# A change to a kernel

A Trainium2 kernel in raw Bass. Each change is traced through the code before it is run; then its result is given, and at the end why.

## The inputs

From the reference program:

~~~python
kernel_name = 'mk_flamingo_gated_d2_seqx_r8_f4e8b2'
~~~

The reference program's inputs, by name, type and shape:

~~~text
x: float32 [4, 256, 256]
ctx_2048: float32 [4, 256, 256]
mask_BxS2_bk0: bool [4, 256]
g_xattn: float32 [2]
g_ffn: float32 [2]
L0_ffn_gate_w: float32 [256, 8]
L0_ffn_w1: float32 [8, 256, 896]
L0_ffn_w2: float32 [8, 896, 256]
L0_ffn_w3: float32 [8, 256, 896]
L1_xattn_norm_w: float32 [256]
L1_xattn_wq: float32 [256, 256]
L1_xattn_wk: float32 [256, 256]
L1_xattn_wv: float32 [256, 256]
L1_xattn_wo: float32 [256, 256]
L1_xattn_wg: float32 [256, 256]
L1_ffn_A: float32 [64, 16, 256]
L1_ffn_B: float32 [64, 256, 16]
L1_ffn_W: float32 [256, 256]
L1_ffn_bias: float32 [256]
~~~

## The kernel

This version passes the check below. Parts that the changes do not touch are left out, as marked.

~~~python
from contextlib import ExitStack
import concourse.bass as bass
from concourse import mybir
from concourse.alu_op_type import AluOpType as ALU
ACT = mybir.ActivationFunctionType
F32 = mybir.dt.float32
F32R = mybir.dt.float32r
BF16 = mybir.dt.bfloat16
I32 = mybir.dt.int32
U32 = mybir.dt.uint32
U8 = mybir.dt.uint8
AX_X = mybir.AxisListType.X
RMAX = bass.bass_isa.ReduceOp.max
P = 128
B, S, D = 4, 256, 256
T = B * S // P
TB = S // P
KD = D // P
FP8_MAX, ACT_EPS, W_EPS = 448.0, 1e-4, 1e-6
LN_EPS, RMS_EPS = 1e-5, 1e-6
E_N, M_F, TOPK = 8, 896, 2
MH = M_F // 2
JF = M_F // P
# ... lines 24 to 33 left out
FIRST, OTHERS = range(TB), range(TB, T)
CHUNKS = [range(0, 2), range(2, 4), range(4, 8)]
X2_BANK = [6, 2]
X3_BANK, Q_BANK = [0, 2, 0], [4, 6, 2]
WE = 2 * KD * M_F + JF * D
WP = WE // W_PIECES
RAW, SLOTS_T = 3, 4
# ... lines 41 to 43 left out
NH, HD = 16, 16
ATT_SCALE = HD ** -0.5
HC = 4
NC = NH // HC
NP = NH // 2
Q_PART = (0, 0, 1)
# ... lines 50 to 54 left out
NA, NR, RTOP = 64, 16, 4
AR = NA * NR
JA = AR // P
def column(e, c):
    return 2 * e + c if c < 2 else 2 * E_N + e
# ... lines 60 to 71 stand in the diff
    out = a["out"]
    ctx = ExitStack()
    with ctx:
        def sb(name, shape, dt=F32):
            return ctx.enter_context(nc.sbuf_tensor(name, shape, dt))
        def sem(name):
            return ctx.enter_context(nc.semaphore(name))
# ... lines 79 to 86 left out
        def float32r(name, at, n):
            return nc.alloc_sbuf_tensor_at(name, [P, n], F32R, offset=W_at + 4 * at)
        ident = sb("ident", [P, P])
# ... lines 90 to 103 left out
        psum = [PS[:, i * BANK:(i + 1) * BANK] for i in range(8)]
        psbf = [x.bitcast(BF16) for x in psum]
        at = [0]
# ... lines 107 to 171 left out
        post = {"slots": [0, (RAW - 1) * WE], "last": [(RAW - 1) * WE, RAW * WE], "highs": [RAW * WE, m_next[0]], "beside": [m_next[0], E_N * WE]}
        def room_at(where, n):
            post[where][0] += n
            assert post[where][0] <= post[where][1]
            return post[where][0] - n
        def room(where, n):
            at = room_at(where, n)
# ... lines 179 to 184 stand in the diff
        q_halves = [q_parts[:, j, :].bitcast(F32).rearrange("p (c t) -> p c t", c=KD) for j in range(2)]
        l1_raw_room = room("last", 3 * KD * D)
        x4_r = float32r("x4T_parts", post["last"][0] - 4 * D, 4 * D)
        l1_raw = l1_raw_room.rearrange("p (w t d) -> p w t d", w=3, t=KD)
        wo_wide_room = room("last", KD * NH * 32)
# ... lines 190 to 194 left out
        Qp = float32r("q_packed", f_at, NP * B * S).rearrange("p (h t) -> p h t", h=NP)
        k_at = post["beside"][0]
        room("beside", NP * B * S)
        Kp = float32r("k_packed", k_at, NP * B * S).rearrange("p (h t) -> p h t", h=NP)
        def rows_of(x, i, first, end):
# ... lines 200 to 218 stand in the diff
        attn = [SCR[:, i * NC * S:(i + 1) * NC * S].rearrange("p (c l) -> p c l", c=NC) for i in range(2)]
        assert 2 * NC * S <= T * D
        x3T = SCR[:, T * D:2 * T * D].rearrange("p (k t) -> p k t", k=KD)
        def f_room(at, n):
            return Qp_room[:, at:at + n]
# ... lines 224 to 229 left out
        uT, uT_whole, uT_lo = (x.rearrange("p (j s) -> p j s", j=JA) for x in (uT_flat, uT_whole_flat, uT_lo_flat))
        norm2 = f_room(7 * AR, NA)
        f_top, unrouted = f_room(7 * AR + 64, 8), f_room(7 * AR + 256, NA)
        routes = [f_room(7 * AR + 96 + i * NA, NA) for i in range(2)]
        v_sum = [f_room(7 * AR + 224 + i * NR, NR) for i in range(2)]
# ... lines 235 to 241 stand in the diff
        HALF = NA // 2
        by_row = lambda x: x.rearrange("p (r a) -> p a r", a=NA)
        from_rows = lambda x: x.rearrange("p (a r) -> p a r", r=NR)
        prep_dst = [by_row(aT[:, n // 2, :])[:, (n % 2) * HALF:(n % 2 + 1) * HALF, :] for n in range(4)]
        prep_lo = [by_row(aT_lo[:, n // 2, :])[:, (n % 2) * HALF:(n % 2 + 1) * HALF, :] for n in range(4)]
        prep_view = [from_rows] * 4 + [lambda x: x] * 5
        prep_src.append([w_raw[:, o, k * P:(k + 1) * P] for k in range(KD) for o in range(KD)])
# ... lines 249 to 255 stand in the diff
        rms = small(T)
        root_spare = small(1)
        mx = small(TB * NH).rearrange("p (t h) -> p t h", t=TB)
        mneg = small(TB * NH).rearrange("p (t h) -> p t h", t=TB)
# ... lines 260 to 335 left out
        s_dn = sem("down_step_done")
        s_yTs, s_yp, s_ys = sem("yT_in_sbuf"), sem("y_in_psum"), sem("y_weighed")
        s_ov_index, s_ov_tiles, s_ov_hT, s_ov_hTs, s_ov_steps = (sem(f"overflow_{x}") for x in ("index", "tiles", "hT", "hTs", "steps"))
# ... lines 339 to 346 left out
        s_kv, s_kvc = sem("kv_products_done"), sem("kv_products_copied")
        s_kpart = sem("key_parts_made")
# ... lines 349 to 355 stand in the diff
        s_l1T, s_l1Tc = sem("layer1_weights_transposed"), sem("layer1_transposes_copied")
# ... lines 357 to 363 stand in the diff
        s_spread = sem("spread_made")
        s_sumst, s_sum, s_inv, s_invw = sem("sums_stored"), sem("sums_landed"), sem("inverses_stored"), sem("inverses_spread_in_sbuf")
        s_og = sem("out_gated")
        s_gt, s_gtc = sem("gate_product_done"), sem("gate_done")
        s_prep, s_preph, s_prepc = (sem(f"map_weights_{x}") for x in ("transposed", "high", "low"))
        s_xlo, s_ulo, s_vs = sem("x4T_low_done"), sem("uT_low_done"), sem("routed_sum_done")
        s_biasr, s_uTw = sem("bias_parts_done"), sem("uT_whole_copied")
        s_S, s_mx = sem("scores_done"), sem("score_max_done")
        s_nm, s_nmp, s_nmc, s_nmd = sem("max_parts_done"), sem("max_transposed"), sem("max_copied"), sem("max_rows_landed")
        s_ST, s_pt = sem("scoresT_done"), sem("probs_done")
        s_PV = sem("pv_done")
        s_vw = sem("values_widened")
# ... lines 376 to 384 left out
        def _(sp):
# ... lines 386 to 418 left out
            for e in range(RAW, E_N):
                sp.wait_ge(s_dn, JF * (e - RAW + 1))
# ... lines 421 to 429 left out
            for i in range(2):
                sp.dma_start(rows_of(Kp, i, ROWS_QK, ROWS_S), ROW_d[0:1, :].unsqueeze(1).to_broadcast([1, NP, B * S])).then_inc(s_kp, 16)
                sp.dma_start(rows_of(Kp, i, ROWS_S, ROWS_ST), ROW_d[1:2, :].unsqueeze(1).to_broadcast([2, NP, B * S])).then_inc(s_kp, 16)
            sp.wait_ge(s_dn, JF * (E_N - 2))
# ... lines 434 to 439 stand in the diff
                with sp.Fori(0, NOV) as i:
                    with sp.If(i < n_over):
# ... lines 442 to 452 left out
            for i, tiles in enumerate(CHUNKS):
                t0, t1 = tiles[0], tiles[-1] + 1
# ... lines 455 to 463 stand in the diff
                for n, j in enumerate(Q_PART):
                    for i in range(2):
                        sp.dma_start(rows_of(Qp, i, n * HD, (n + 1) * HD)[:, :, part],
                                     QP_d[j].rearrange("(h i d) t -> i d h t", i=2, d=HD)[i][:, :, part]).then_inc(s_qpk[h], 16)
            def max_rows(b):
                sp.wait_ge(s_nmc, b + 1)
                for j in range(2):
# ... lines 471 to 477 stand in the diff
                             a["L1_ffn_B"][:, j * P:(j + 1) * P, :].rearrange("a p r -> p a r")).then_inc(s_ffb, 16)
            def inverses_through_memory(b):
                sp.wait_ge(s_A, NC * b + NC)
                sp.dma_start(SUM_d.rearrange("(c j) l -> j c l", j=HC), attn[b % 2][HD:P:32, :, :]).then_inc(s_sumst, 16)
                sp.wait_ge(s_sumst, 16 * (b + 1))
                sp.dma_start(sums, SUM_d.rearrange("h (i x) -> (h i) x", x=NH * S // P)).then_inc(s_sum, 16)
                sp.wait_ge(s_r, b + 1)
                sp.dma_start(INV_d.rearrange("h (i x) -> (h i) x", x=NH * S // P), sums).then_inc(s_inv, 16)
                sp.wait_ge(s_inv, 16 * (b + 1))
                for j in range(HC):
# ... lines 488 to 496 stand in the diff
            with sp.Fori(0, T) as t:
                store(t)
            sp.wait_ge(s_out, 16 * T)
        @block.gpsimd
        def _(pool):
# ... lines 502 to 561 left out
            def key_parts(c):
# ... lines 563 to 565 left out
                nc.gpsimd.tensor_tensor(k_low[:, half], k32[:, half], k_high[:, half].bitcast(F32), ALU.subtract).then_inc(s_kpart, 1)
# ... lines 567 to 581 left out
            def widen_values(b):
                nc.gpsimd.tensor_copy(v_wide[:, :, :, 0:HD],
                                      v_rows[:, bass.ds(b * TB * D, TB * D)].rearrange("p (m h d) -> p m h d", m=TB, d=HD)).then_inc(s_vw, 1)
            def prepare():
                pool.wait_ge(s_dn, JF * (E_N - 2))
# ... lines 587 to 591 left out
                nc.gpsimd.affine_select(out=heads, in_=heads, compare_op=ALU.not_equal, fill=1.0,
                                        base=0, pattern=[[-HC, NC], [-1, HC], [0, 32]], channel_multiplier=1).then_inc(s_spread, 1)
# ... lines 594 to 655 left out
            def uT_low(t):
                for h in range(2):
                    pool.wait_ge(s_uTw, 2 * t + h + 1)
                    half = slice(4 * h, 4 * h + 4)
                    nc.gpsimd.tensor_tensor(uT_lo[:, half, :], uT_whole[:, half, :], uT[:, half, :].bitcast(F32), ALU.subtract).then_inc(s_ulo, 1)
# ... lines 661 to 680 left out
        def _(act):
# ... lines 682 to 686 left out
            for n in range(2):
                nc.scalar.activation(kv_wT[:, n, :, :], psum[n].rearrange("p (k c) -> p k c", k=KD), ACT.Copy).then_inc(s_kvTc, 1)
            act.wait_ge(s_kvT, 2)
            for n in range(4):
                nc.scalar.activation(ctxT[:, n // 2, (n % 2) * BANK:(n % 2 + 1) * BANK], psum[2 + n], ACT.Copy).then_inc(s_kvTc, 1)
# ... lines 692 to 695 left out
            for n, bank in enumerate((0, 1, 6, 7)):
                act.wait_ge(s_kv, n + 1)
                nc.scalar.activation(k32[:, n * BANK:(n + 1) * BANK], psum[bank], ACT.Copy).then_inc(s_kvc, 1)
            def split_high(e, n):
                if n == 0:
                    act.wait_ge(s_w[e % RAW], 48 * (e // RAW + 1))
                    if e >= 2:
                        act.wait_ge(s_h3, JF * (e - 1))
                if n == 4 and e >= 2:
                    act.wait_ge(s_dn, JF * (e - 1))
                part = slice(n * WP, (n + 1) * WP)
                nc.scalar.activation(w_hi[e % 2][:, part], wt(e)[:, part], ACT.Copy).then_inc(s_whi, 1)
            act.wait_ge(s_tr, 1)
            for k in range(KD):
                nc.scalar.activation(qxT[:, k, :], psbf[4 + k][:, 0:T * P], ACT.Copy).then_inc(s_trc, 1)
# ... lines 711 to 713 left out
            nc.scalar.activation(qcT[:, 0, :], psbf[2][:, 0:T * P], ACT.Copy).then_inc(s_trc, 1)
# ... lines 715 to 719 left out
            for t in range(T):
                act.wait_ge(s_xa, t + 1)
                for n in range(TB):
                    last = nc.scalar.activation(cs[:, t * D + n * P:t * D + (n + 1) * P], psum[t][:, n * P:(n + 1) * P], ACT.Copy,
                                                scale=coef[:, t, 0, n:n + 1])
                last.then_inc(s_blk, 1)
            root(2, EARLY)
            def copy_values(n):
                act.wait_ge(s_kv, n + 5)
                nc.scalar.activation(v32[:, n * BANK:(n + 1) * BANK], psum[n], ACT.Copy).then_inc(s_kvc, 1)
# ... lines 730 to 733 left out
            for n in range(4):
# ... lines 735 to 737 left out
                nc.scalar.activation(xnT[:, n % 2, (n // 2) * BANK:(n // 2 + 1) * BANK], psum[X2_BANK[n // 2] + n % 2], ACT.Copy).then_inc(s_x2Tc, 1)
# ... lines 739 to 742 left out
            def x_high(e):
                act.wait_ge(s_xTp, e + 1)
                nc.scalar.activation(xT_hi[e % 2], banks(6), ACT.Copy).then_inc(s_xhi, 1)
# ... lines 746 to 750 left out
            def h_high(n):
                act.wait_ge(s_hm, n + 1)
                if n >= SLOTS_T:
                    act.wait_ge(s_dn, n - SLOTS_T + 1)
                nc.scalar.activation(hT_hi[:, n % SLOTS_T, :], h_s[n % 2], ACT.Copy).then_inc(s_hhi, 1)
            def copy_yT(e):
                act.wait_ge(s_dn, JF * (e + 1))
                if e:
                    act.wait_ge(s_yp, e)
                nc.scalar.activation(yT_s[:, :, 0:CAP], banks(4), ACT.Copy).then_inc(s_yTs, 1)
            def weigh_y(e, c):
# ... lines 762 to 765 left out
                nc.scalar.activation(ys[e % 2][0:n, c, :], psum[6 + c // 2][0:n, (c % 2) * D:(c % 2 + 1) * D], ACT.Copy,
                                     scale=slot_gate[0:n, col:col + 1]).then_inc(s_ys, 1)
# ... lines 768 to 791 left out
            with act.If(0 < n_over):
                with act.Fori(0, NOV) as i:
                    with act.If(i < n_over):
                        act.wait_ge(s_xTp, i + E_N + 1)
                        nc.scalar.activation(xoT, psum[6][:, 0:D].rearrange("p (k s) -> p k s", k=KD), ACT.Copy).then_inc(s_xhi, 1)
# ... lines 797 to 800 left out
                        act.wait_ge(s_dn, i + NSTEP + 1)
                        nc.scalar.activation(yo, psum[7][:, 0:D], ACT.Copy, scale=slot_gate[:, bass.ds(i + NCOL, 1)]).then_inc(s_ys, 1)
                act.sem_inc(s_alone, 1)
            nc.scalar.activation(root_spare, eps_ln[:, 0:1], ACT.Sqrt)
# ... lines 805 to 810 stand in the diff
                nc.scalar.activation(rms[:, t], rms[:, t], ACT.Sqrt).then_inc(s_std, 1)
            root(4, FIRST)
            root_rms(5, FIRST)
            for i, tiles in enumerate(CHUNKS):
                at, n = tiles[0] * P, len(tiles) * P
                for k in range(KD):
                    act.wait_ge(s_x3T, 2 * i + k + 1)
                    nc.scalar.activation(x3T[:, k, at:at + n], psum[X3_BANK[i] + k][:, 0:n], ACT.Copy,
                                         scale=nw[:, k:k + 1]).then_inc(s_x3Tc, 1)
# ... lines 820 to 822 left out
                for c in range(KD):
                    act.wait_ge(s_q, 2 * i + c + 1)
                    nc.scalar.activation(q_parts[:, 0, c * B * S + at:c * B * S + at + n], psum[Q_BANK[i] + c][:, 0:n], ACT.Copy, scale=ATT_SCALE).then_inc(s_qh, 1)
# ... lines 826 to 829 left out
            for n in range(2):
                nc.scalar.activation(wo_wT[:, 2 * n:2 * n + 2, :], psum[2 + n].rearrange("p (c o) -> p c o", c=2), ACT.Copy).then_inc(s_l1Tc, 1)
            def copy_x4T(t, u, bank=4, at=0):
                act.wait_ge(s_fT, t + 1)
                if not isinstance(t, int) or t >= 2:
                    act.wait_ge(s_xlo, t - 1)
# ... lines 836 to 844 stand in the diff
                    act.wait_ge(s_ST, g + 1)
                    if hp % 2 == 0 and (not isinstance(b, int) or g >= 4):
                        act.wait_ge(s_PV, b * 4 + hp // 2 - 1)
                    nc.scalar.activation(probs[hp % 4].rearrange("p g m l -> p (g m l)"), PS[:, 2 * BANK:4 * BANK], ACT.Exp).then_inc(s_pt, 1)
                    if hp == 0 and b:
# ... lines 850 to 862 stand in the diff
                    copy_chunk(b, 3, u)
            def copy_chunk(b, c, u):
                act.wait_ge(s_PV, b * 4 + c + 1)
                if c == 0 and (not isinstance(b, int) or b >= 2):
                    act.wait_ge(s_O, b - 1)
                nc.scalar.activation(attn[u][:, c, :], psum[6][:, 0:S], ACT.Copy).then_inc(s_A, 1)
# ... lines 869 to 875 left out
            def copy_uT(t):
                for h in range(2):
# ... lines 878 to 880 left out
                    src = psum[4 + h].rearrange("p (j s) -> p j s", s=P)
                    nc.scalar.activation(uT[:, 4 * h:4 * h + 4, :], src, ACT.Copy).then_inc(s_uTc, 1)
                    nc.scalar.activation(uT_whole[:, 4 * h:4 * h + 4, :], src, ACT.Copy).then_inc(s_uTw, 1)
# ... lines 884 to 904 left out
        def _(v):
# ... lines 906 to 964 left out
            nc.vector.tensor_tensor(qx_bf, xs, mag, ALU.subtract).then_inc(s_qx, 1)
# ... lines 966 to 968 left out
            nc.vector.tensor_tensor(qc_bf, cs, mag_c, ALU.subtract).then_inc(s_qc, 1)
# ... lines 970 to 1023 left out
            nc.vector.tensor_tensor(wtk[:, 0:T], t8[:, :, 1], t8[:, :, 0], ALU.subtract).then_inc(s_dl, 1)
# ... lines 1025 to 1088 left out
            def x_low(e):
                v.wait_ge(s_xhi, e + 1)
                nc.vector.tensor_tensor(xT_lo[e % 2], banks(6), xT_hi[e % 2].bitcast(F32), ALU.subtract).then_inc(s_xlo2, 1)
# ... lines 1092 to 1095 left out
            def h_low(n):
                v.wait_ge(s_hhi, n + 1)
                nc.vector.tensor_tensor(hT_lo[:, n % SLOTS_T, :], h_s[n % 2], hT_hi[:, n % SLOTS_T, :].bitcast(F32), ALU.subtract).then_inc(s_hlo, 1)
# ... lines 1099 to 1117 left out
            with v.If(0 < n_over):
# ... lines 1119 to 1140 left out
                with v.Fori(0, NOV) as i:
                    with v.If(i < n_over):
# ... lines 1143 to 1149 left out
                        nc.vector.tensor_copy(hoT[:, 4:JF, :], psum[5][:, 0:(JF - 4) * P].rearrange("p (j s) -> p j s", s=P)).then_inc(s_ov_hTs, 1)
# ... lines 1151 to 1157 left out
            def both_norms(n, tiles):
                t = slice(tiles[0], tiles[-1] + 1)
# ... lines 1160 to 1165 stand in the diff
            both_norms(5, FIRST)
            normalise(x3n, FIRST).then_inc(s_x3n, 1)
            for i in (1, 2):
                v.wait_ge(s_x2[i], 16)
            variances(OTHERS)
            mean_square(6, OTHERS)
            both_norms(7, OTHERS)
            for tiles in CHUNKS[1:]:
                normalise(x3n, tiles).then_inc(s_x3n, 1)
            for i, tiles in enumerate(CHUNKS):
                at, n = tiles[0] * P, len(tiles) * P
                for c in range(KD):
                    part = slice(c * B * S + at, c * B * S + at + n)
                    v.wait_ge(s_qh, 2 * i + c + 1)
                    nc.vector.scalar_tensor_tensor(q_parts[:, 1, part], psum[Q_BANK[i] + c][:, 0:n], ATT_SCALE, q_parts[:, 0, part].bitcast(F32),
                                                   ALU.mult, ALU.subtract).then_inc(s_qp, 1)
            nc.vector.tensor_copy(ones_part[0:1, :], ones_row[0:1, :])
            link(nc.vector.tensor_copy(bias_parts[0:1, 0:D], bias_row[0:1, :]))
            nc.vector.tensor_tensor(bias_parts[0:1, D:2 * D], bias_row[0:1, :], bias_parts[0:1, 0:D].bitcast(F32), ALU.subtract).then_inc(s_biasr, 1)
            by_head = mx.rearrange("p t (i h) -> p i t h", i=2)
            def max_pair(b, hp):
                if b and hp == 0:
                    v.wait_ge(s_nm, b)
                v.wait_ge(s_S, b * NP + hp + 1)
                at = pair_banks(b, hp)
                nc.vector.tensor_reduce(by_head[:, :, :, hp], PS[:, at * BANK:(at + 2) * BANK].rearrange("p (i t m) -> p i t m", i=2, t=TB),
                                        AX_X, ALU.max).then_inc(s_mx, 1)
            def max_parts(b):
                v.wait_ge(s_mx, b * NP + NP)
                nc.vector.tensor_scalar(mneg, mx, -1.0, NO_KEY, ALU.mult, ALU.min).then_inc(s_nm, 1)
            def max_copy(b):
# ... lines 1197 to 1199 left out
                at = max_bank(b)
                nc.vector.tensor_copy(mT[0:NH, 0, :], psum[at][0:NH, 0:S]).then_inc(chain, 1)
                v.wait_ge(chain, b + 1)
                nc.vector.tensor_tensor(mT[0:NH, 1, :], psum[at][0:NH, 0:S], mT[0:NH, 0, :].bitcast(F32), ALU.subtract).then_inc(s_nmc, 1)
            def invert_sums(b):
                if b < THROUGH_MEMORY:
                    v.wait_ge(s_sum, 16 * (b + 1))
                    raw, done = sums, sums
                else:
                    v.wait_ge(s_D0, b + 1 - THROUGH_MEMORY)
                    raw, done = inv_raw[0:NH, :], inv[0:NH, :]
                nc.vector.tensor_scalar(raw, sums if b < THROUGH_MEMORY else psum[7][0:NH, 0:S], 1.0 / -MASKED, None, ALU.max).then_inc(chain2, 1)
                v.wait_ge(chain2, b + 1)
                nc.vector.reciprocal(done, raw).then_inc(s_r, 1)
            def apply_inverses(b, g, u):
                half = attn[u][:, 2 * g:2 * g + 2, :].rearrange("p c l -> p (c l)")
                if b < THROUGH_MEMORY:
                    v.wait_ge(s_invw, 16 * HC * (b + 1))
                    inverses = inv_wide[:, 2 * g:2 * g + 2, :].rearrange("p c l -> p (c l)")
                else:
                    v.wait_ge(s_rp, 2 * (b - THROUGH_MEMORY) + g + 1)
                    inverses = psum[7]
                nc.vector.tensor_tensor(half, half, inverses, ALU.mult).then_inc(s_an, 1)
            def gate_out(b):
                v.wait_ge(s_O, b + 1)
# ... lines 1225 to 1235 stand in the diff
                nc.vector.tensor_scalar(x4n[u], X[:, bass.ds(t, 1), :].rearrange("p t d -> p (t d)"), mean_of(t), rstd[:, bass.ds(t, 1)],
                                        ALU.subtract, ALU.mult).then_inc(s_xf, 1)
            def mean_of(t):
                return mv[:, bass.ds(t, 1), 0:1].rearrange("p t o -> p (t o)")
# ... lines 1240 to 1273 stand in the diff
            max_copy(0)
            for hp in range(AHEAD):
                max_pair(1, hp)
# ... lines 1277 to 1284 stand in the diff
            FS = 4
            def route(t, u):
# ... lines 1287 to 1336 left out
        def _(pe):
# ... lines 1338 to 1440 left out
            def down(e, j):
# ... lines 1442 to 1456 left out
                last.then_inc(s_dn, 1)
# ... lines 1458 to 1479 left out
            with pe.If(0 < n_over):
# ... lines 1481 to 1483 left out
                with pe.Fori(0, NOV) as i:
                    with pe.If(i < n_over):
# ... lines 1486 to 1506 left out
                        last.then_inc(s_dn, 1)
# ... lines 1508 to 1512 left out
            for n in range(2):
                for k in range(KD):
# ... lines 1515 to 1524 stand in the diff
                    last.then_inc(s_x3T, 1)
                pe.wait_ge(s_x3Tc, 2 * i + 2)
                for c in range(KD):
                    for k in range(KD):
                        last = nc.tensor.matmul(psum[Q_BANK[i] + c][:, 0:n], qg_wT[:, 0, k, c * P:(c + 1) * P], x3T[:, k, at:at + n],
                                                start=(k == 0), stop=(k == KD - 1))
                    last.then_inc(s_q, 1)
            def gate(t):
                for k in range(KD):
                    last = nc.tensor.matmul(psum[4 + t // 2][:, (t % 2) * D:(t % 2 + 1) * D], x3T[:, k, t * P:(t + 1) * P], qg_wT[:, 1, k, :],
                                            start=(k == 0), stop=(k == KD - 1))
                if t % 2:
# ... lines 1537 to 1544 stand in the diff
                    for lt in range(TB):
                        for i in range(2):
                            rows = slice(i * ROW_HALF, i * ROW_HALF + ROWS_S)
                            last = nc.tensor.matmul(psum[at + i][:, lt * S:(lt + 1) * S], Qp[rows, hp, b * S + lt * P:b * S + (lt + 1) * P],
# ... lines 1549 to 1567 left out
            def pv(b, c):
                pe.wait_ge(s_pt, b * 8 + 2 * c + 2)
                if c == 0:
                    pe.wait_ge(s_vw, b + 1)
# ... lines 1572 to 1579 left out
            def gather_sums(b, u):
                pe.wait_ge(s_A, b * 4 + 4)
                if not isinstance(b, int) or b:
                    pe.wait_ge(s_og, b)
                for c in range(NC):
                    last = nc.tensor.matmul(psum[7][0:NH, 0:S], sum_cols[:, c * NH:(c + 1) * NH], attn[u][:, c, :],
                                            start=(c == 0), stop=(c == NC - 1))
                last.then_inc(s_D0, 1)
            def inverse_rows(b, g):
                pe.wait_ge(s_r, b + 1)
                if g:
                    pe.wait_ge(s_an, 2 * b + 1)
                for c in range(2):
                    last = nc.tensor.matmul(psum[7][:, c * S:(c + 1) * S], spread[:, 2 * g + c, :], inv, start=True, stop=True)
                last.then_inc(s_rp, 1)
            def out_product(b, u, lt):
# ... lines 1596 to 1602 stand in the diff
                    last = nc.tensor.matmul(psum[7][:, lt * D:(lt + 1) * D], attn[u][:, c, lt * P:(lt + 1) * P], wo_wT[:, c, :],
# ... lines 1604 to 1619 stand in the diff
                for k in range(KD):
                    last = nc.tensor.transpose(psum[bank][:, at + k * P:at + (k + 1) * P], x4n[u][:, k * P:(k + 1) * P], ident[:, :])
                last.then_inc(s_fT, 1)
            def attention(b, u):
                ahead = b + 1 < B
                for hp in range(8):
# ... lines 1626 to 1667 stand in the diff
                    last = nc.tensor.transpose(psum[2 + c // 2][:, (c % 2) * D + o * P:(c % 2) * D + (o + 1) * P],
                                               wo_wide[:, o, c * HC:(c + 1) * HC, :].rearrange("p h w -> p (h w)"), ident[:, :])
# ... lines 1670 to 1672 left out
            pe.wait_ge(s_qpk[1], 16 * 2 * len(Q_PART))
# ... lines 1674 to 1679 left out
            def vectors(t, u):
                pe.wait_ge(s_fTc, 2 if isinstance(t, int) and t == 0 else t + 1)
                if isinstance(t, int) and t == 0:
                    pe.wait_ge(s_prepc, len(prep_src))
# ... lines 1684 to 1704 left out
            def base(t, u):
# ... lines 1706 to 1713 left out
                acc = psum[6 + u][:, 0:D]
                for h in range(2):
                    nc.tensor.matmul(acc, ones_part[0:1, :], bias_parts[0:1, h * D:(h + 1) * D], start=(h == 0), stop=False)
                for k in range(KD):
                    nc.tensor.matmul(acc, x4T[u][:, k, :], wT[:, k, :], start=False, stop=False)
                    nc.tensor.matmul(acc, x4T[u][:, k, :], wT_lo[:, k, :], start=False, stop=False)
                    nc.tensor.matmul(acc, x4T_lo[u][:, k, :], wT[:, k, :], start=False, stop=False)
            def delta_high(t, u, h):
                pe.wait_ge(s_uTc, 2 * t + h + 1)
# ... lines 1723 to 1729 stand in the diff
                    pe.wait_ge(s_ulo, 2 * t + h + 1)
                    for j in range(4 * h, 4 * h + 4):
                        last = nc.tensor.matmul(acc, uT_lo[:, j, :], bT[:, j, :], start=False, stop=(j == JA - 1))
                last.then_inc(s_D, 1)
            def maps(t, u, ahead=3):
# ... lines 1735 to 1780 left out
~~~

## The check

Each version is built for the chip and then run in the instruction-level simulator with its race detector on. The run must end, and the outputs must be finite and agree with the reference within bounds. A version can fail by a data race, a semaphore race, a deadlock, NaN or inf, wrong values, a read of memory that it has not written, or a refusal by the build. The simulator fills memory that was never written with NaN and refuses most reads of bytes that still belong to an earlier tile.

## Change 1, to the kernel above

~~~diff
--- before.py
+++ after.py
@@ -60,12 +60,16 @@
 def pair_ahead(b, hp):
     return (b + 1, AHEAD + hp) if hp < NP - AHEAD else (b + 2, hp - AHEAD)
 def pair_banks(b, hp):
-    return 4 * (hp % 2) if b else 0
+    return (4 if b else 2) * (hp % 2)
 def max_bank(b):
     return 7 if b else 0
-THROUGH_MEMORY = 2
+THROUGH_MEMORY = 3
+MAPS_EARLY = 4
+MAP_STEPS = {(B - 2, 5): 4, (B - 2, 6): 5, (B - 2, 7): 6, (B - 1, 1): 7, (B - 1, 2): 8}
 def score_groups(b, hp):
-    return 3 if b == 0 or hp in (1, 3, 5) else 1
+    return (3, 2 + hp % 2, 2 - hp % 2)[b]
+def map_bank(n):
+    return 2 * (n < MAPS_EARLY) + n % 2
 def bc(ap, n):
     return ap.unsqueeze(2).to_broadcast([ap.shape[0], ap.shape[1], n])
 def flamingo(nc, a):
@@ -179,6 +183,8 @@
             return W[:, at:at + n]
         def room_r(where, name, n):
             return float32r(name, room_at(where, n), n)
+        probs_w = room("highs", 4 * 1024)
+        a_raw = probs_w[:, 0:JA * D].rearrange("p (j d) -> p j d", j=JA)
         q_at = post["highs"][0]
         q_parts_room = room("highs", 2 * KD * B * S)
         q_parts = float32r("q_parts", q_at, 2 * KD * B * S).rearrange("p (j n) -> p j n", j=2)
@@ -200,19 +206,19 @@
             return x[i * ROW_HALF + first:i * ROW_HALF + end].bitcast(F32)
         v_wide = room("beside", TB * NH * 32).rearrange("p (m h w) -> p m h w", m=TB, h=NH)
         v_rows = room("last", T * D)
-        bT_lo = float32r("bT_low", post["last"][0] - T * D, T * D).rearrange("p (j d) -> p j d", j=JA)
-        probs_w = room("highs", 4 * 1024)
-        wT_lo = float32r("wT_low", E_N * WE + 2 * T * D, KD * D).rearrange("p (k n) -> p k n", k=KD)
+        bT_lo = [float32r(name, at, JA // 2 * D).rearrange("p (j d) -> p j d", j=JA // 2)
+                 for name, at in (("bT_low_first", E_N * WE + T * D + NC * S), ("bT_low_second", post["last"][0] - T * D))]
+        wT_lo = float32r("wT_low", q_at + KD * AR + 2 * KD * D, KD * D).rearrange("p (k n) -> p k n", k=KD)
         probs = [probs_w[:, i * 1024:(i + 1) * 1024].rearrange("p (g m l) -> p g m l", g=2, m=TB) for i in range(4)]
         gate_s = room("slots", T * D)
         misc_room = room_r("beside", "bias_parts", 2 * D + P)
         inv_raw, inv = room("slots", S), room("last", S)
         spread = room("last", NC * P).rearrange("p (c m) -> p c m", c=NC)
         o_tmp = room("highs", TB * D)
-        a_raw = room("highs", JA * D).rearrange("p (j d) -> p j d", j=JA)
         b_raw = q_parts_room[:, 0:KD * AR].rearrange("p (j n) -> p j n", j=KD)
         w_raw = q_parts_room[:, KD * AR:KD * AR + KD * D].rearrange("p (t d) -> p t d", t=KD)
         aT = room_r("highs", "aT_high", KD * AR).rearrange("p (k n) -> p k n", k=KD)
+        aT_lo = room_r("highs", "aT_low", KD * AR).rearrange("p (k n) -> p k n", k=KD)
         bT = room_r("highs", "bT_high", JA * D).rearrange("p (j d) -> p j d", j=JA)
         wT = float32r("wT_high", q_at + KD * AR + KD * D, KD * D).rearrange("p (k n) -> p k n", k=KD)
         x3n = SCR[:, 0:T * D]
@@ -235,7 +241,6 @@
         mT = float32r("max_rows", E_N * WE + 2 * T * D, 2 * S).rearrange("p (j l) -> p j l", j=2)
         inv_wide = SCR[:, T * D:T * D + NC * S].rearrange("p (c l) -> p c l", c=NC)
         sums = small(NH * S // P)
-        aT_lo = float32r("aT_low", E_N * WE + T * D, KD * AR).rearrange("p (k n) -> p k n", k=KD)
         bias_parts, ones_part = misc_room[:, 0:2 * D], misc_room[:, 2 * D:2 * D + P]
         assert AR == B * S and 7 * AR + 256 + NA * RTOP <= NP * B * S
         prep_src = [[a_raw[:, (n % 2) * 4 + j, (n // 2) * P:(n // 2 + 1) * P] for j in range(4)] for n in range(4)]
@@ -249,7 +254,7 @@
         prep_dst.append(wT.rearrange("p k n -> p (k n)"))
         prep_src += [[b_raw[:, o, j * P:(j + 1) * P] for j in (2 * n, 2 * n + 1) for o in range(KD)] for n in range(JA // 2)]
         prep_lo.append(wT_lo.rearrange("p k n -> p (k n)"))
-        prep_lo += [bT_lo[:, 2 * n:2 * n + 2, :].rearrange("p j d -> p (j d)") for n in range(JA // 2)]
+        prep_lo += [bT_lo[n // 2][:, 2 * (n % 2):2 * (n % 2) + 2, :].rearrange("p j d -> p (j d)") for n in range(JA // 2)]
         prep_scale = [1.0] * 5 + [1.0 / RTOP ** 2] * 4
         prep_dst += [bT[:, 2 * n:2 * n + 2, :].rearrange("p j d -> p (j d)") for n in range(JA // 2)]
         nw = small(KD)
@@ -349,7 +354,7 @@
         s_maskrow = sem("mask_row_made")
         s_kvst, s_kpst = sem("values_and_rows_stored"), sem("key_parts_stored")
         s_prew = sem("layer1_weights_landed")
-        s_ffw = sem("ffn1_weights_landed")
+        s_ffa, s_ffw = sem("ffn1_A_landed"), sem("ffn1_W_landed")
         s_kp = sem("keys_packed")
         s_vr = sem("values_landed")
         s_wop = sem("wo_widened")
@@ -357,7 +362,7 @@
         s_x3n = sem("x3n_done")
         s_x3T, s_x3Tc = sem("x3n_transposed"), sem("x3n_transposes_copied")
         s_q, s_qh, s_qp = sem("q_done"), sem("q_high_done"), sem("q_parts_done")
-        s_qst, s_qpk = ([sem(f"{x}{h}") for h in range(2)] for x in ("q_parts_stored", "q_packed"))
+        s_qst, s_qpk = ([sem(f"{x}{h}") for h in range(len(CHUNKS))] for x in ("q_parts_stored", "q_packed"))
         s_last = sem("last_tile_added")
         s_ffb = sem("ffn1_B_landed")
         s_A, s_D0, s_r, s_rp, s_an = (sem(x) for x in ("pv_copied", "sums_gathered", "sums_inverted", "inverses_spread", "halves_normalised"))
@@ -434,6 +439,8 @@
             for n, w in enumerate(("L1_xattn_wq", "L1_xattn_wg", "L1_xattn_wo")):
                 sp.dma_start(l1_raw[:, n, :, :], a[w].rearrange("(t p) d -> p t d", p=P)).then_inc(s_prew, 16)
             sp.dma_start(v_rows.rearrange("p (t d) -> p t d", d=D), V_d.rearrange("(t p) d -> p t d", p=P)).then_inc(s_vr, 16)
+            sp.wait_ge(s_dn, JF * (E_N - 1))
+            sp.dma_start(a_raw, a["L1_ffn_A"].rearrange("a r d -> (a r) d").rearrange("(j p) d -> p j d", p=P)).then_inc(s_ffa, 16)
             sp.wait_ge(s_eid, 1)
             n_over = sp.value_load(over_i[0:1, 0:1], min_val=0, max_val=NOV)
             with sp.If(0 < n_over):
@@ -455,9 +462,9 @@
                 sp.dma_start(X[:, t0:t1, :], ACC_d[t0 * P:t1 * P, :].rearrange("(t p) d -> p t d", p=P)).then_inc(s_x2[i], 16)
             for i in range(2):
                 sp.dma_start(rows_of(Qp, i, ROWS_QK, ROWS_S), ROW_d[1:2, :].unsqueeze(1).to_broadcast([1, NP, B * S])).then_inc(s_kp, 16)
-            for h, (tiles, made) in enumerate(((FIRST, 2), (OTHERS, 6))):
+            for h, tiles in enumerate(CHUNKS):
                 part = slice(tiles[0] * P, (tiles[-1] + 1) * P)
-                sp.wait_ge(s_qp, made)
+                sp.wait_ge(s_qp, KD * (h + 1))
                 for j in range(2):
                     sp.dma_start(QP_d[j].rearrange("(c p) t -> p c t", p=P)[:, :, part], q_halves[j][:, :, part]).then_inc(s_qst[h], 16)
                 sp.wait_ge(s_qst[h], 32)
@@ -471,7 +478,6 @@
                     for i in range(2):
                         sp.dma_start(rows_of(Qp, i, ROWS_S + j, ROWS_S + j + 1)[:, :, bass.ds(b * S, S)], mT[i * NP:(i + 1) * NP, j, :].bitcast(F32)).then_inc(s_nmd, 16)
             max_rows(0)
-            sp.dma_start(a_raw, a["L1_ffn_A"].rearrange("a r d -> (a r) d").rearrange("(j p) d -> p j d", p=P)).then_inc(s_ffw, 16)
             sp.dma_start(w_raw, a["L1_ffn_W"].rearrange("(t p) d -> p t d", p=P)).then_inc(s_ffw, 16)
             for j in range(KD):
                 sp.dma_start(b_raw[:, j, :].rearrange("p (a r) -> p a r", r=NR),
@@ -488,9 +494,10 @@
                     sp.dma_start(inv_wide[j * 32:(j + 1) * 32, :, :],
                                  INV_d.rearrange("(c j) l -> j c l", j=HC)[j:j + 1, :, :].to_broadcast([32, NC, S])).then_inc(s_invw, 16)
             for b in range(1, B):
-                if 0 <= b - 2 < THROUGH_MEMORY:
+                if b >= 2:
                     inverses_through_memory(b - 2)
                 max_rows(b)
+            inverses_through_memory(B - 2)
             def store(t):
                 sp.wait_ge(s_fin, t + 1)
                 sp.dma_start(out.rearrange("b s d -> (b s) d")[bass.ds(t * P, P), :], X[:, bass.ds(t, 1), :].rearrange("p t d -> p (t d)")).then_inc(s_out, 16)
@@ -805,6 +812,11 @@
             act.wait_ge(s_l1T, 1)
             for n in range(2):
                 nc.scalar.activation(qg_wT[:, n, :, :], psum[n].rearrange("p (k c) -> p k c", k=KD), ACT.Copy).then_inc(s_l1Tc, 1)
+            def map_weights(n):
+                act.wait_ge(s_prep, n + 1)
+                nc.scalar.activation(prep_dst[n], prep_view[n](psum[map_bank(n)]), ACT.Copy, scale=prep_scale[n]).then_inc(s_preph, 1)
+            for n in range(MAPS_EARLY):
+                map_weights(n)
             def root_rms(n, tiles):
                 t = slice(tiles[0], tiles[-1] + 1)
                 act.wait_ge(s_var, n)
@@ -836,9 +848,6 @@
                 src = psum[bank][:, at:at + D].rearrange("p (k s) -> p k s", k=KD)
                 nc.scalar.activation(x4T_whole[u], src, ACT.Copy)
                 nc.scalar.activation(x4T[u], src, ACT.Copy).then_inc(s_fTc, 1)
-            def map_weights(n):
-                act.wait_ge(s_prep, n + 1)
-                nc.scalar.activation(prep_dst[n], prep_view[n](psum[n % 2]), ACT.Copy, scale=prep_scale[n]).then_inc(s_preph, 1)
             def exps(b, u):
                 for hp in range(NH // 2):
                     g = b * 8 + hp
@@ -850,13 +859,11 @@
                         copy_chunk(b - 1, 3, 1 - u)
                     if hp % 2 == 0 and hp:
                         copy_chunk(b, hp // 2 - 1, u)
-                    if isinstance(b, int) and b == B - 1 and hp < len(prep_dst) - 2:
-                        map_weights(hp)
-                    if isinstance(b, int) and b == B - 1 and hp == 4:
+                    if (b, hp) in MAP_STEPS:
+                        map_weights(MAP_STEPS[b, hp])
+                    if b == B - 1 and hp == 5:
                         root(8, EARLY)
-                if isinstance(b, int) and b == B - 1:
-                    for n in range(len(prep_dst) - 2, len(prep_dst)):
-                        map_weights(n)
+                if b == B - 1:
                     act.wait_ge(s_fT, 2)
                     copy_x4T(0, 0, 1, 0)
                     copy_x4T(1, 1, 1, D)
@@ -1160,6 +1167,13 @@
                 v.wait_ge(s_std, n)
                 link(nc.vector.reciprocal(rms[:, t], rms[:, t]))
                 link(nc.vector.tensor_tensor(rstd[:, t], rstd[:, t], rms[:, t], ALU.mult))
+            def map_weights(n):
+                if n == len(prep_dst) - JA // 4:
+                    v.wait_ge(s_vw, B)
+                v.wait_ge(s_preph, n + 1)
+                nc.vector.scalar_tensor_tensor(prep_lo[n], prep_view[n](psum[map_bank(n)]), prep_scale[n], prep_dst[n].bitcast(F32), ALU.mult, ALU.subtract).then_inc(s_prepc, 1)
+            for n in range(MAPS_EARLY):
+                map_weights(n)
             v.wait_ge(s_x2[0], 16)
             variances(FIRST)
             mean_square(4, FIRST)
@@ -1225,11 +1239,6 @@
                 if not isinstance(b, int) or b:
                     v.wait_ge(s_oe, b)
                 nc.vector.scalar_tensor_tensor(o_tmp, psum[7], tg[:, 1:2], gate_s[:, bass.ds(b * TB * D, TB * D)], ALU.mult, ALU.mult).then_inc(s_og, 1)
-            def map_weights(n):
-                if n == len(prep_dst) - JA // 2:
-                    v.wait_ge(s_vw, B)
-                v.wait_ge(s_preph, n + 1)
-                nc.vector.scalar_tensor_tensor(prep_lo[n], prep_view[n](psum[n % 2]), prep_scale[n], prep_dst[n].bitcast(F32), ALU.mult, ALU.subtract).then_inc(s_prepc, 1)
             def norm_tile(t, u):
                 if not isinstance(t, int) or t >= 2:
                     v.wait_ge(s_fT, t - 1)
@@ -1240,34 +1249,28 @@
             def attention(b, u):
                 ahead = b + 1 < B
                 for hp in range(8):
-                    if b >= 2 and hp == 1:
+                    if (b, hp) in ((2, 4), (3, 2)):
                         gate_out(b - 2)
-                    if ahead and b and hp == 3:
+                    if b and hp == 3:
                         invert_sums(b - 1)
                     if pair_ahead(b, hp)[0] < B:
                         max_pair(*pair_ahead(b, hp))
-                    if not ahead and hp == 2:
-                        invert_sums(b - 1)
-                    if not ahead and hp in (5, 6):
-                        apply_inverses(b - 1, hp - 5, 1 - u)
-                    if ahead and b and hp == 6:
-                        apply_inverses(b - 1, 0, 1 - u)
-                        apply_inverses(b - 1, 1, 1 - u)
                     if ahead and hp == AHEAD - 1:
                         max_parts(b + 1)
                     if ahead and hp == AHEAD:
                         max_copy(b + 1)
-                    if not ahead and hp < len(prep_dst) - 2:
-                        map_weights(hp)
-                    if not ahead and hp == 7:
-                        gate_out(b - 1)
-                    if not ahead and hp == 2:
+                    if (b, hp) in MAP_STEPS:
+                        map_weights(MAP_STEPS[b, hp])
+                    if b == B - 1 and hp == 4:
                         v.wait_ge(s_oe, B // 2)
                         variances(EARLY)
-                    if not ahead and hp == 6:
+                    if b == B - 1 and hp == 6:
                         invert_std(8, EARLY)
                         norm_tile(0, 0)
                         norm_tile(1, 1)
+                    if b and hp == 7:
+                        apply_inverses(b - 1, 0, 1 - u)
+                        apply_inverses(b - 1, 1, 1 - u)
             for hp in range(NP):
                 max_pair(0, hp)
             max_parts(0)
@@ -1277,8 +1280,7 @@
             v.wait_ge(s_spread, 1)
             for b in range(B):
                 attention(b, b % 2)
-            for n in range(len(prep_dst) - 2, len(prep_dst)):
-                map_weights(n)
+            gate_out(B - 2)
             invert_sums(B - 1)
             apply_inverses(B - 1, 0, 1)
             apply_inverses(B - 1, 1, 1)
@@ -1515,10 +1517,26 @@
                     for c in range(KD):
                         last = nc.tensor.transpose(psum[n][:, k * D + c * P:k * D + (c + 1) * P], l1_raw[:, n, c, k * P:(k + 1) * P], ident[:, :])
             last.then_inc(s_l1T, 1)
+            def map_weights(n):
+                if n == 0:
+                    pe.wait_ge(s_ffa, 16)
+                if n == MAPS_EARLY:
+                    pe.wait_ge(s_mx, NP * B)
+                    pe.wait_ge(s_ffw, 16)
+                    pe.wait_ge(s_ffb, 32)
+                if n >= 2:
+                    pe.wait_ge(s_prepc, n - 1)
+                for j, src in enumerate(prep_src[n]):
+                    last = nc.tensor.transpose(psum[map_bank(n)][:, j * P:(j + 1) * P], src, ident[:, :])
+                last.then_inc(s_prep, 1)
+            for n in range(MAPS_EARLY):
+                map_weights(n)
             pe.wait_ge(s_l1Tc, 2)
             for i, tiles in enumerate(CHUNKS):
                 at, n = tiles[0] * P, len(tiles) * P
                 pe.wait_ge(s_x3n, i + 1)
+                if i == 1:
+                    pe.wait_ge(s_prepc, MAPS_EARLY)
                 for k in range(KD):
                     for t, tt in enumerate(tiles):
                         last = nc.tensor.transpose(psum[X3_BANK[i] + k][:, t * P:(t + 1) * P], x3n[:, tt * D + k * P:tt * D + (k + 1) * P], ident[:, :])
@@ -1537,8 +1555,8 @@
                     last.then_inc(s_gt, 1)
             def scores(b, hp, groups=1):
                 g, at = b * NP + hp, pair_banks(b, hp)
-                if g:
-                    pe.wait_ge(s_mx, g if b == 0 or g == NP else g - 1)
+                if g >= 2:
+                    pe.wait_ge(s_mx, g - 1)
                 if b == 1 and hp == 0:
                     pe.wait_ge(s_nmc, 1)
                 for again in range(groups):
@@ -1596,7 +1614,7 @@
                 if lt == 0:
                     pe.wait_ge(s_an, 2 * b + 2)
                     if b < THROUGH_MEMORY:
-                        pe.wait_ge(s_nmc, b + 3)
+                        pe.wait_ge(s_nmc, min(b + 3, B))
                     if b:
                         pe.wait_ge(s_og, b)
                 for c in range(NC):
@@ -1604,16 +1622,6 @@
                                             start=(c == 0), stop=(c == NC - 1))
                 if lt == TB - 1:
                     last.then_inc(s_O, 1)
-            def map_weights(n):
-                if n == 0:
-                    pe.wait_ge(s_nmc, B)
-                    pe.wait_ge(s_ffw, 32)
-                    pe.wait_ge(s_ffb, 32)
-                if n >= 2:
-                    pe.wait_ge(s_prepc, n - 1)
-                for j, src in enumerate(prep_src[n]):
-                    last = nc.tensor.transpose(psum[n % 2][:, j * P:(j + 1) * P], src, ident[:, :])
-                last.then_inc(s_prep, 1)
             def transpose_x4(t, u, bank=4, at=0):
                 pe.wait_ge(s_xf, t + 1)
                 pe.sem_inc(s_alone, 1)
@@ -1626,42 +1634,34 @@
                     if hp == 0:
                         pe.wait_ge(s_nmd, 64 * (b + 1))
                     scores_T(b, hp)
+                    if b == 1 and hp == 0:
+                        pe.wait_ge(s_qpk[2], 16 * 2 * len(Q_PART))
                     if b and hp == 0:
                         pv(b - 1, 3)
-                    if b >= 2 and hp == 0:
-                        out_product(b - 2, u, 1)
                     if hp and hp % 2 == 0:
                         pv(b, hp // 2 - 1)
-                    if not ahead and hp == 2:
-                        gather_sums(b - 1, 1 - u)
-                    if not ahead and hp in (4, 5):
-                        inverse_rows(b - 1, hp - 4)
+                    if (b, hp) in ((2, 1), (2, 3), (3, 0), (3, 1)):
+                        out_product(b - 2, u, hp // (4 - b))
                     if pair_ahead(b, hp)[0] < B:
                         scores(*pair_ahead(b, hp), score_groups(b, hp))
                     if ahead and hp == AHEAD:
                         max_transposes(b + 1)
-                    if not ahead and hp in (6, 7):
-                        out_product(b - 1, 1 - u, hp - 6)
-                    if ahead and b and hp == 7:
-                        out_product(b - 1, 1 - u, 0)
-                    if not ahead and hp < len(prep_src) - 2:
-                        map_weights(hp)
+                    if (b, hp) in MAP_STEPS:
+                        map_weights(MAP_STEPS[b, hp])
                 if not ahead:
-                    for n in range(len(prep_src) - 2, len(prep_src)):
-                        map_weights(n)
-                    pe.wait_ge(s_prepc, len(prep_src) - 1)
                     transpose_x4(0, 0, 1, 0)
                     transpose_x4(1, 1, 1, D)
                     pv(b, 3)
+                    for lt in range(TB):
+                        out_product(b - 1, 1 - u, lt)
             pe.wait_ge(s_kp, 16 * (2 * len(K_PART) + 6))
             pe.wait_ge(s_qpk[0], 16 * 2 * len(Q_PART))
             for hp in range(NP):
                 scores(0, hp)
                 if hp == 0:
-                    pe.wait_ge(s_qp, 4)
+                    pe.wait_ge(s_qp, KD * len(CHUNKS))
                 gate(hp)
             max_transposes(0)
-            pe.wait_ge(s_qp, 6)
             pe.wait_ge(s_wop, 1)
             for c in range(NC):
                 for o in range(KD):
@@ -1723,7 +1723,7 @@
                 acc = psum[6 + u][:, 0:D]
                 for j in range(4 * h, 4 * h + 4):
                     nc.tensor.matmul(acc, uT[:, j, :], bT[:, j, :], start=False, stop=False)
-                    nc.tensor.matmul(acc, uT[:, j, :], bT_lo[:, j, :], start=False, stop=False)
+                    nc.tensor.matmul(acc, uT[:, j, :], bT_lo[j // 4][:, j % 4, :], start=False, stop=False)
             def delta_low(t, u):
                 acc = psum[6 + u][:, 0:D]
                 for h in range(2):
~~~

### Trace

1. Hunks in order.
- `pair_banks`: batch 0 alternates banks 0-1 and 2-3. `THROUGH_MEMORY` goes 2 to 3; `MAP_STEPS`, `map_bank` and a tuple `score_groups` are added.
- `probs_w` moves to the head of "highs", with `a_raw` over it. `bT_lo` is split, `wT_lo` moves into the `q_parts` room, and `aT_lo` gets its own room.
- `s_ffa` is split off `s_ffw`. `s_qst` and `s_qpk` become one per chunk (3).
- SP: `a_raw` loads after `s_dn` 49, the Q packing goes by `CHUNKS`, and `inverses_through_memory` covers b = 0..2.
- ACT and DVE: `map_weights` 0..3 run early and 4..8 by `MAP_STEPS`. `gate_out`, `invert_sums` and `apply_inverses` move.
- PE: early maps, a new `s_prepc` wait at chunk 1, `s_mx` waits of g - 1, a `s_qpk[2]` wait at (1, 0), and moved `out_product` calls. `delta_high` indexes `bT_lo[j // 4]`.

2. Value of `AHEAD`, whose line is left out. `pair_ahead` returns `(b + 2, hp - AHEAD)` from hp = NP - AHEAD. With NP = 8, the sequence continues at pair 0 only if NP - AHEAD = AHEAD, so AHEAD = 4. `max_parts(b + 1)` at hp 3 agrees, because (b, 3) gives (b+1, 7).

3. Score banks. Pairs (0,0), (0,1), (0,2) use banks 0-1, 2-3, 0-1. g = 2 waits `s_mx` 1, which is the read of (0,0). (0,1) enters banks 2-3 after `s_qp` 6, when the chunk 2 Q products there have been read. For g = 8, `s_nmc` 1 covers all of batch 0. g = 9 waits 8, and g = 10 waits 9, the read of (1,0) in banks 0-1. The alternation holds. The tuple in `score_groups` is only reached for b = 0..2, since (3, x) gives batch 4 or 5.

4. Space. Of the rooms counted here, "highs" held q_parts 4096 + probs 4096 + o_tmp 512 + a_raw 2048 + aT 2048 + bT 2048 = 14848 words. These rooms now take 4096 + 4096 + 512 + 2048 + 2048 + 2048 = 14848, so there is no growth. `wT_lo` covers q_at + 3072..3584, after `wT` at 2560..3072 and inside 4096. First `bT_lo` half: SCR + 3072..4096, above `inv_wide` at 2048..3072 and over `x3T`, which `gate` finished reading in batch 0. Second half: the first 1024 words of `v_rows`, guarded by `v.wait_ge(s_vw, B)` at n = 9 - 2 = 7, exactly the first map that writes it.

5. Does `a_raw` land on live weights? It takes 2048 words from 3·WE after `s_dn` 49, when expert 6 is finished. The exact placement of `w_hi` is in left-out lines, as are the overflow buffers, so no fault is shown. Later `probs` writes wait on `s_ST`, which PE raises after its early transposes of `a_raw`.

6. Early maps. n = 0..3 use banks 2, 3, 2, 3. n = 2 waits `s_prepc` 1 and n = 3 waits 2. Chunk 1 of x3 enters banks 2-3 after `s_prepc` 4. ACT then DVE read a bank in the order given by `s_preph`. No cycle appears: SP issues `a_raw` independently of these maps.

7. Late maps. n = 4 at (2,5) waits `s_mx` 32. DVE issues `max_pair(3,7)` at (2,3), so that is reachable. Banks 0-1 are then free. At n = 7 DVE needs `s_vw` 4. PE has already issued `pv(2,3)` at (3,0), so the widening of batch 3 need not depend on a later DVE step.

8. Chunked Q packing. `CHUNKS` are tiles 0-1, 2-3, 4-7, thus batch 0, batch 1, batches 2-3. The old second half was `OTHERS`, tiles 2..7, so the unchanged `pe.wait_ge(s_qpk[1], ...)` covered batches 1 to 3. Now it covers only columns 256..511. The wait for columns 512..1023 is `if b == 1 and hp == 0: pe.wait_ge(s_qpk[2], ...)`.

9. Is batch 2 read before that wait? PE in attention(0), hp = 0..3, issues scores (1,4)..(1,7). At hp = 4, `pair_ahead(0, 4)` is (2, 0), and 2 < B, so `scores(2, 0, 3)` runs. It reads `Qp[rows, hp, b * S + lt * P : ...]`, columns 512..639 for lt = 0. hp = 5..7 issue (2,1)..(2,3) likewise. All four precede (1,0).

10. Does another wait carry it? `scores` waits only on `s_mx` (g = 16 waits 15) and, for g = 8, `s_nmc`. `s_mx` counts score reductions of batches 0 and 1. `s_qp` 6 says the parts exist in `q_parts`, not that they went through `QP_d` into `Qp`. `scores_T(0, 0)` is preceded by `s_nmd` 64, counting the `max_rows(0)` transfers that SP issued after the packing. The Trainium skill's DMA page says completion is not FIFO per issuing engine: a later k = 1 DMA's semaphore reaching 16 says nothing about an earlier k = 16 DMA's other 15 engines. The `max_rows` copies move 8 rows (k = 8) and the packing copies 16 (k = 16), so `s_nmd` does not order all the `s_qpk[2]` writes against this read. SP has no printed wait on `s_qpk` either. The read of batch 2's Q rows is unordered with the DMA that writes them.

11. Bank 7 around the moved `gate_out`. Formerly DVE ran `gate_out(0)` at (2,1), ahead of `max_parts(3)` at (2,3). Now it runs at (2,4), after `max_parts(3)` has raised `s_nm`. PE's `max_transposes(3)` at (2,4) writes bank 7, which `gate_out(0)` still reads. An `s_og` wait may stand in the left-out body of `max_transposes`, so this stays possible only.

12. `out_product(1, 0)` at (3,0) waits `s_nmc` min(4, 4) and `s_og` 1. DVE gives both at (2,4), so these two waits do not hang.

13. Forecast: the banks, rooms and map counts mostly close. The strongest fault is the missing order between the chunk 2 packing DMAs and `scores(2, 0)` at attention(0), hp 4, with the bank 7 overlap second. Both would appear as data races. The residual doubt is whether the detector takes one queue's transfers as ordered through `s_nmd`.

Verdict before the run: it fails with a data race (chance of passing: 22 in 100).

### Result

The version failed with a data race.

~~~text
RaceCondition: Single-core race (core 0)
READ(q_packed_64) without proper synchronization with prior op WRITE(q_packed_64) that updates q_packed2 to 16, but this READ only waited on q_packed2 >= 0. The prior op is SDMA packets on HWDGE queue of SP (qSPDynamicHW) engines 0,1,2,3,4,5,6,7,8,9,10,11,12,13,14,15 (#81 on engine 0).
Prior Instruction I-236 :  SP DMACopy wait:S[q_parts_stored2]>=32 out=[dt.float32@q_packed_64_set+512:[[8192, 16], [1024, 8], [1, 512]]] in=[dt.float32@query_parts_set+512:[[1024, 16], [32768, 8], [1, 512]]] queue=qSPDynamicHW mode=Copy oob_is_err=True cce_op=AluOpType.bypass single_packet=False ant_dge_precooked=True  update:S[q_packed2]+=16
Current Instruction I-4794 :  PE Matmult wait:S[score_max_done]>=15 out=[dt.float32@PS_set:[[4096, 128], [1, 256]]] in=[dt.float32r@k_packed_65_set+512:[[8192, 49], [1, 256]], dt.float32r@q_packed_64_set+512:[[8192, 49], [1, 128]]] start_tensor_calc=True stop_tensor_calc=True tile_size=(64, 128) tile_position=(0, 0) 
~~~

## Trying a fix

Steps 8 to 10 found this: the SP copy I-236 writes Q columns 512 onward under `q_packed2`, and I-4794 is `scores(2, 0, 3)` with `score_max_done` 15. The `s_qpk[2]` wait must precede it. Step 11's possible bank 7 overlap gets an `s_og` wait.

~~~diff
--- before.py
+++ after.py
@@ -1635,5 +1635,5 @@
                         pe.wait_ge(s_nmd, 64 * (b + 1))
                     scores_T(b, hp)
-                    if b == 1 and hp == 0:
+                    if b == 0 and hp == NP - AHEAD:
                         pe.wait_ge(s_qpk[2], 16 * 2 * len(Q_PART))
                     if b and hp == 0:
@@ -1646,4 +1646,6 @@
                         scores(*pair_ahead(b, hp), score_groups(b, hp))
                     if ahead and hp == AHEAD:
+                        if b == 2:
+                            pe.wait_ge(s_og, 1)
                         max_transposes(b + 1)
                     if (b, hp) in MAP_STEPS:
~~~

PE now waits for all 96 counts of `s_qpk[2]` before its first batch 2 score. SP issues those copies before `max_rows(0)`, so no cycle arises. The `s_og` wait needs `gate_out(0)`, whose `s_O` 1 comes from `out_product(0, 1)` at (2, 3), earlier on PE; it is harmless if already present. The remaining risk is a hidden race in the moved rooms, above all `a_raw` after `s_dn` 49. Chance of passing: 77 in 100.

The patched version passed the check.

The check passed; the patched version was not run on a chip. Moving the `s_qpk[2]` wait cures the reported race and keeps the three-part packing; `scores(2, 0)` can no longer run ahead of the chunk's packing. The `s_og` wait guesses at the left-out body of `max_transposes`. The need for this wait is not proven. `gate_out(0)` reads bank 7 and `max_transposes(3)` writes it, so the two must be ordered in any case; if the left-out body already orders them, the added wait is redundant.

## Why change 1 failed

Before the change, the wait on `s_qpk[1]` stood ahead of attention and covered `OTHERS`, tiles 2 to 7, so every look-ahead read of batches 1 to 3 had its order. The Trainium skill's DMA page says completion is not FIFO per issuing engine and that the full increment shows the data landed. So a wait for the writers' own full count before the first reader, by PE itself or by an engine whose later signal PE waits for, would order it; no such wait is printed before `scores(2, 0)`, and the `max_rows` copies that `s_nmd` counts run on fewer engines (k = 8) than the packing copies (k = 16). By that rule a chip could read stale Q rows too; how often was not run.

The trace in hindsight. Steps 8 to 10 decided it: the narrowed `s_qpk[1]`, the first read at attention(0), hp 4, and the rejection of `s_nmd` as an order.

Step 2 inferred `AHEAD`. The reported wait for 15 follows from g = 16 whatever `AHEAD` is, and the count of 0 shows only that the read came before the wait at (1, 0), which fits 4 but does not prove it. Placing the wait at `hp == NP - AHEAD` is right without that inference, since `pair_ahead` turns to the batch after next there.

Step 5 rested on left-out placements; the patched version keeps them and passed. Step 11's doubt about bank 7 rested on a left-out body. The patched version adds an `s_og` wait there, so its pass does not show whether an order already stood there. The failing run does settle step 13's residual doubt: the detector does not take the transfers as ordered through `s_nmd`.

To carry over. When a DMA group and its semaphore are split into smaller parts, find the first reader of each part through any look-ahead issue order, here `pair_ahead`, and check that a wait for the part's own full count stands before it, on the reader's engine or on one whose later signal the reader waits for; the semaphore of a later transfer on the same HWDGE queue (SP or ACT) that runs on fewer engines than carry the bytes read does not replace it.
